# A change to a kernel

A Trainium2 kernel in raw Bass. Each change is traced through the code before it is run; then its result is given, and at the end why.

## The inputs

The reference program's inputs, by name, type and shape:

~~~text
x: float32 [8, 64, 512]
ctx_2048: float32 [8, 1601, 512]
L0_xattn_ln_w: float32 [512]
L0_xattn_ln_b: float32 [512]
L0_xattn_wq: float32 [2048, 512]
L0_xattn_wq_scale: float32 []
L0_xattn_q_in_scale: float32 [512]
L0_xattn_wqx: float32 [2048, 512]
L0_xattn_wqx_scale: float32 []
L0_xattn_qx_in_scale: float32 [512]
L0_xattn_wk: float32 [1024, 512]
L0_xattn_wk_scale: float32 []
L0_xattn_k_in_scale: float32 [512]
L0_xattn_wv: float32 [1024, 512]
L0_xattn_wv_scale: float32 []
L0_xattn_v_in_scale: float32 [512]
L0_xattn_w_kv_x: float32 [2048, 512]
L0_xattn_qln_w: float32 [128]
L0_xattn_qln_b: float32 [128]
L0_xattn_kln_w: float32 [128]
L0_xattn_kln_b: float32 [128]
L0_xattn_qxln_w: float32 [128]
L0_xattn_qxln_b: float32 [128]
L0_xattn_kxln_w: float32 [128]
L0_xattn_kxln_b: float32 [128]
L0_xattn_wproj: float32 [512, 4096]
L0_xattn_proj_w_scale: float32 []
L0_xattn_proj_in_scale: float32 []
L0_xattn_proj_smooth: float32 [4096]
L0_attn_gamma: float32 [512]
L0_attn_beta: float32 [512]
L0_attn_W1: float32 [128, 512]
L0_attn_b1: float32 [128]
L0_attn_W2: float32 [64, 128]
L0_attn_b2: float32 [64]
L0_attn_W3: float32 [1, 64]
L0_attn_b3: float32 [1]
L0_attn_Wqkv: float32 [192, 512]
L0_attn_bqkv: float32 [192]
L0_attn_Wout: float32 [512, 64]
L0_attn_bout: float32 [512]
L0_ffn_w1: float32 [2048, 512]
L0_ffn_b1: float32 [2048]
L0_ffn_w2: float32 [512, 2048]
L0_ffn_b2: float32 [512]
~~~

## The kernel

This version passes the check below. Parts that the changes do not touch are left out, as marked.

~~~python
from contextlib import ExitStack
import concourse.bass as bass
from concourse import mybir
P = 128
F32 = mybir.dt.float32
F32R = mybir.dt.float32r
BF16 = mybir.dt.bfloat16
FP8 = mybir.dt.float8e4
ALU = mybir.AluOpType
ACTF = mybir.ActivationFunctionType
AX = mybir.AxisListType
EPS = 1e-5
# ... lines 13 to 32 left out
class Core:
# ... lines 34 to 36 left out
        self.PE, self.DVE, self.ACT, self.POOL, self.SP = nc.tensor, nc.vector, nc.scalar, nc.gpsimd, nc.sync
# ... lines 38 to 46 left out
    def sb(self, stack, name, shape, dt=F32):
        return stack.enter_context(self.nc.sbuf_tensor(name, shape, dt))
    def ps(self, stack, name, shape):
        return stack.enter_context(self.nc.psum_tensor(name, shape, F32))
    def sem(self, name):
        return self.stack.enter_context(self.nc.semaphore(name))
# ... lines 53 to 73 left out
    def load_constants(self):
# ... lines 75 to 78 left out
        self.ACT.activation(self.warm[:], self.minus_half[:, 0:1], ACTF.Copy)
        for eng in (self.PE, self.ACT):
            eng.wait_ge(self.const_in, 16)
class Norm:
# ... lines 83 to 86 left out
        core = self.c
# ... lines 88 to 91 left out
    def vector_stats(self, t, src):
        V = self.c.DVE
        V.bn_stats(self.stats[:, t, :], src[:, t, :]).then_inc(self.stat_done, 1)
        V.wait_ge(self.stat_done, 2 * t + 1)
        V.bn_aggr(self.mv[:, t, :], self.stats[:, t, :]).then_inc(self.stat_done, 1)
    def vector_apply(self, t, src, dst):
        V = self.c.DVE
        V.wait_ge(self.root_done, 2 * (t // 2) + 2)
        V.tensor_scalar(dst[:, t, :], src[:, t, :], self.mv[:, t, 0:1], self.rstd[:, t:t + 1],
                        ALU.subtract, ALU.mult).then_inc(self.out_done, 1)
    def gpsimd(self, pair):
        G = self.c.POOL
        two = slice(2 * pair, 2 * pair + 2)
        G.wait_ge(self.stat_done, 4 * pair + 4)
        G.tensor_scalar(self.ve[:, two], self.mv[:, two, 1], 1.0 + EPS, EPS * EPS, ALU.mult, ALU.add).then_inc(self.root_done, 1)
        G.wait_ge(self.root_done, 2 * pair + 1)
        G.tensor_tensor(self.rstd[:, two], self.ve[:, two], self.c.minus_half[:, 0:2], ALU.pow).then_inc(self.root_done, 1)
class Features:
# ... lines 110 to 113 left out
    def tensor(self, t, src, banks):
        PE = self.c.PE
        for c in range(4):
            mm = PE.transpose(banks[c][:, t * P:(t + 1) * P], src[:, t, c * P:(c + 1) * P], self.c.ident[:])
            if t == 3:
                mm.then_inc(self.turned, 1)
    def scalar(self, c, dst, banks, scale, shift):
        A = self.c.ACT
        A.wait_ge(self.turned, c + 1)
        A.activation(dst[:, c, :], banks[c], ACTF.Identity, scale=self.c.col(scale, c),
                     bias=self.c.col(shift, c)).then_inc(self.even_moved, 1)
    def vector(self, c, dst, banks, scale, shift):
        V = self.c.DVE
# ... lines 127 to 129 left out
class Quant:
# ... lines 131 to 135 left out
        core, self.sets, self.tiles = self.c, sets, tiles
# ... lines 137 to 139 left out
    def scalar_scale(self, k, src, recip):
        A, s = self.c.ACT, k % self.sets
        after(A, self.lifted, k - self.sets + 1)
        for c in range(self.tiles):
            ins = A.activation(self.y[:, s, c, :], src[:, c, :], ACTF.Copy, scale=recip[:, c:c + 1])
# ... lines 145 to 147 left out
        A.activation(self.grid[:, s, :, :], self.y[:, s, :, :], ACTF.Abs, scale=2.0 ** 20).then_inc(self.sized, 1)
    def vector_round(self, k, dst):
        V, s = self.c.DVE, k % self.sets
# ... lines 151 to 158 left out
        V.tensor_tensor(dst, self.lift[:], grid, ALU.subtract).then_inc(self.done, 1)
class Context:
# ... lines 161 to 163 left out
        self.core = core
        dram, sem = core.dram, core.stage_sem
# ... lines 166 to 183 left out
        core, C = self.core, self.C
# ... lines 185 to 206 left out
    def load(self, whose, k):
        SP = self.core.SP
        src, staged, hi, lo = self.piece(whose, k)
        after(SP, self.piece_lo, whose * self.PIECES + k - self.RING + 1)
        SP.dma_start(staged, src).then_inc(self.piece_in[k % self.RING], 16)
    def high(self, whose, k):
        A = self.core.ACT
        src, staged, hi, lo = self.piece(whose, k)
# ... lines 215 to 221 left out
        A.activation(hi, staged, ACTF.Copy).then_inc(self.piece_hi, 1)
    def low(self, whose, k):
        V = self.core.DVE
        src, staged, hi, lo = self.piece(whose, k)
        V.wait_ge(self.piece_hi, whose * self.PIECES + k + 1)
        V.tensor_tensor(lo, staged, hi.bitcast(F32), ALU.subtract).then_inc(self.piece_lo, 1)
# ... lines 228 to 233 left out
        V = self.core.DVE
# ... lines 235 to 237 left out
    def split_wk(self, n):
# ... lines 239 to 251 left out
        G.tensor_tensor(lo, self.wk_raw[:], hi.bitcast(F32), ALU.subtract).then_inc(self.wk_split, 1)
# ... lines 253 to 259 left out
def attend(core, tail):
# ... lines 261 to 263 left out
    PE, V, A, G, SP = core.PE, core.DVE, core.ACT, core.POOL, core.SP
    dram, sem, ident = core.dram, core.stage_sem, core.ident
# ... lines 266 to 271 left out
    with ExitStack() as stack:
        def sb(name, shape, dt=F32):
            return core.sb(stack, name, shape, dt)
# ... lines 275 to 407 left out
        def tensor():
# ... lines 409 to 461 left out
            def item(i):
# ... lines 463 to 580 left out
            for i in range(4, ITEMS):
                item(i)
# ... lines 583 to 655 left out
        def vector():
            def keys_low(n, j):
# ... lines 658 to 660 left out
                V.tensor_tensor(kx_lo[:, n % 2, c0:c0 + w], kx_ps[:, u, 0:w],
                                kx_hi[:, n % 2, c0:c0 + w].bitcast(F32), ALU.subtract).then_inc(kx_split, 1)
            def weights_low(n, c):
# ... lines 664 to 668 left out
                V.scalar_tensor_tensor(w_lo[n % 2][:, c, :], w_raw[:, n % 2, c, :], w_sc[:, 4 * sc + c:4 * sc + c + 1],
                                       w_hi[n % 2][:, c, :].bitcast(F32), ALU.mult, ALU.subtract).then_inc(lo_done, 1)
# ... lines 671 to 696 left out
            def query_low(m):
                V.wait_ge(q_high, m + 1)
                after(V, scored, 4 * m)
                V.scalar_tensor_tensor(q_lo[:], q_f[:], core.col("kxln_w"), q_hi[:].bitcast(F32), ALU.mult,
                                       ALU.subtract).then_inc(q_split, 1)
# ... lines 702 to 720 left out
            def prob_low(n, t):
# ... lines 722 to 724 left out
                V.tensor_tensor(pt_lo[0:rows, t % 2, 0:cols], t_ps[0:rows, t % 2, 0:cols],
                                pt_hi[0:rows, t % 2, 0:cols].bitcast(F32), ALU.subtract).then_inc(pt_split, 1)
# ... lines 727 to 734 left out
            def own_less_maximum(u):
# ... lines 736 to 740 left out
                V.tensor_tensor(own_p[:].rearrange("p (b j) -> p b j", b=2), s3,
                                own_mx[:].unsqueeze(2).broadcast_to([P, 2, 64]), ALU.subtract).then_inc(own_less, 1)
# ... lines 743 to 754 left out
            def round_outputs(u):
# ... lines 756 to 762 left out
                V.tensor_tensor(o_cat[:], o_res[:], o_grid[:], ALU.subtract).then_inc(o_rounded, 1)
# ... lines 764 to 772 left out
            def ternary_make(k):
                w = k // 16
                V.wait_ge(t_lower, k + 1)
                V.scalar_tensor_tensor(t_raw[k % 2], t_raw[k % 2], t_thr[:, 0, w:w + 1], t_below[:, k % 2, :], ALU.is_ge,
                                       ALU.subtract).then_inc(t_made, 1)
# ... lines 778 to 838 left out
            for n in range(-1, N):
# ... lines 840 to 861 left out
                if v:
                    V.wait_ge(ut_high, n + 1)
                    V.tensor_tensor(ut[:, :, 1, :], t_ps[:, 0, :].rearrange("p (i r) -> p i r", i=C),
                                    ut[:, :, 0, :].bitcast(F32), ALU.subtract).then_inc(ut_split, 1)
# ... lines 866 to 924 left out
        def scalar():
            def keys_high(n, j):
# ... lines 927 to 931 left out
                A.activation(kx_hi[:, n % 2, c0:c0 + w], kx_ps[:, u, 0:w], ACTF.Copy).then_inc(kx_high, 1)
                after(A, ssq_done, n)
                A.activation(sq[:, j, 0:w], kx_ps[:, u, 0:w], ACTF.Square).then_inc(squared, 1)
            def squares_out(n):
                A.wait_ge(ssq_done, n + 1)
                after(A, col_in, 16 * n)
                A.activation(ssq_sb[:, 0:WIDE], ssq_ps[:, 0:WIDE], ACTF.Copy, scale=1.0 / P).then_inc(ssq_moved, 1)
# ... lines 939 to 941 left out
            def weights_high(n, c):
# ... lines 943 to 947 left out
                A.activation(w_hi[n % 2][:, c, :], w_raw[:, n % 2, c, :], ACTF.Copy,
# ... lines 949 to 953 left out
            def prob_high(n, t):
# ... lines 955 to 958 left out
                A.activation(pt_hi[0:rows, t % 2, 0:cols], t_ps[0:rows, t % 2, 0:cols], ACTF.Copy).then_inc(pt_high, 1)
            def own_queries(u):
                A.wait_ge(own_turned, u + 1)
                after(A, own_scored, u)
                A.activation(own_qT[:].rearrange("p b h s -> p h b s"),
                             ssq_ps[:, 0:2 * P].rearrange("p (h b s) -> p h b s", h=2, b=2), ACTF.Identity,
                             scale=core.col("qln_w"), bias=core.col("qln_b")).then_inc(own_q_moved, 1)
                A.activation(own_kT[:], ssq_ps[:, 2 * P:3 * P], ACTF.Identity, scale=core.col("kln_w"),
                             bias=core.col("kln_b")).then_inc(own_k_moved, 1)
            def own_prob(u):
# ... lines 969 to 971 left out
                for b2 in range(2):
                    half = slice(64 * b2, 64 * b2 + 64)
                    A.activation(own_pT[half, b2, :], ssq_ps[half, 0:P], ACTF.Copy).then_inc(own_p_moved, 1)
            def own_exponentials(u):
                A.wait_ge(own_less, u + 1)
                A.activation(own_p[:], own_p[:], ACTF.Exp, scale=SCALE).then_inc(own_exped, 1)
            def scale_outputs(u):
# ... lines 979 to 983 left out
                for h in range(4):
                    part = slice(64 * (h % 2), 64 * (h % 2) + 64)
                    A.activation(o_y[:, h // 2, part], o_res[:, h // 2, part], ACTF.Copy,
                                 scale=recip_o[:, head + h:head + h + 1])
                for h in range(2):
                    part = slice(64 * h, 64 * h + 64)
                    ins = A.activation(o_y[:, 2:4, part], o_res[:, 2:4, part], ACTF.Copy,
# ... lines 991 to 994 left out
                A.activation(o_grid[:], o_y[:], ACTF.Abs, scale=2.0 ** 20).then_inc(o_sized, 1)
            def ternary_sum(k):
                A.wait_ge(t_in[k % 2], 16 * (k // 2 + 1))
                A.activation(t_raw[k % 2], t_raw[k % 2], ACTF.Abs,
# ... lines 999 to 1010 left out
            for i in range(ITEMS):
# ... lines 1012 to 1031 left out
                if t < 3:
                    A.wait_ge(product_done, i + 1)
                    after(A, out_stored[t], stored_before(n))
                    A.activation(out_sb[:, t, :], mm_ps[t], ACTF.Copy).then_inc(out_act, 1)
            A.wait_ge(product_done, ITEMS)
            for n in range(-1, N):
# ... lines 1038 to 1050 left out
                if v:
# ... lines 1052 to 1054 left out
                    A.activation(u_sb[:], u_ps[:], ACTF.Copy, scale=inv_sum[:, 0:1]).then_inc(u_moved, 1)
# ... lines 1056 to 1061 left out
                    A.activation(ut[:, :, 0, :], t_ps[:, 0, :].rearrange("p (i r) -> p i r", i=C), ACTF.Copy).then_inc(ut_high, 1)
# ... lines 1063 to 1065 left out
                if s:
                    A.wait_ge(bias_set, n + 2)
                    after(A, inv_done, n + 1)
                    A.activation(prob[:, 0:SK], prob[:, 0:SK], ACTF.Exp, bias=exp_bias[:, 0:1], scale=SCALE,
# ... lines 1070 to 1094 left out
        def gpsimd():
# ... lines 1096 to 1103 left out
            def split_wv(n):
# ... lines 1105 to 1109 left out
                G.tensor_tensor(wv_lo[:], wv_raw[:], wv_hi[:].bitcast(F32), ALU.subtract).then_inc(wv_split, 1)
            def query_norm(m):
# ... lines 1112 to 1120 left out
                G.tensor_scalar(q_n[:], q_nat[:, m % 2, :], q_mv[:, 0:1], q_rs[:], ALU.subtract, ALU.mult).then_inc(q_normed, 1)
# ... lines 1122 to 1126 left out
            def own_norm(u):
# ... lines 1128 to 1134 left out
                for k in range(3):
                    part = own_in_sb[:, u % 2, k * P:(k + 1) * P]
                    ins = G.tensor_scalar(part, part, own_mv[:, k, 0:1], own_rs[:, k:k + 1], ALU.subtract, ALU.mult)
# ... lines 1138 to 1156 left out
            for pair in range(2):
                norm.gpsimd(pair)
# ... lines 1159 to 1198 left out
        def sync():
# ... lines 1200 to 1275 left out
            def load_ternary(k, again):
                w, i = divmod(k, 16)
                if w == 0:
                    src = dram["ffn_w1T"][P * (i // 4):P * (i // 4) + P, 512 * (i % 4):512 * (i % 4) + 512]
                else:
                    src = dram["ffn_w2T"][P * i:P * i + P, :]
# ... lines 1282 to 1288 left out
                SP.dma_start(t_raw[k % 2], src).then_inc(t_in[k % 2], 16)
# ... lines 1290 to 1400 left out
class TileNorm:
# ... lines 1402 to 1406 left out
        core, tag = self.c, self.tag
        self.stats, self.mv = core.sb(stack, f"tstats_{tag}", [P, 4, 6]), core.sb(stack, f"tmv_{tag}", [P, 4, 2])
        self.ve, self.rstd = core.sb(stack, f"tve_{tag}", [P, 4]), core.sb(stack, f"trstd_{tag}", [P, 4])
    def vector_stats(self, t, src):
        V = self.c.DVE
        V.bn_stats(self.stats[:, t, :], src[:, t, :]).then_inc(self.stat_done, 1)
        V.wait_ge(self.stat_done, t + 1)
        V.bn_aggr(self.mv[:, t, :], self.stats[:, t, :]).then_inc(self.mv_done, 1)
    def vector_apply(self, t, src, dst):
        V = self.c.DVE
        V.wait_ge(self.rstd_done, t + 1)
        V.tensor_scalar(dst[:, t, :], src[:, t, :], self.mv[:, t, 0:1], self.rstd[:, t:t + 1],
                        ALU.subtract, ALU.mult).then_inc(self.out_done, 1)
# ... lines 1420 to 1425 left out
class TwiceNorm(TileNorm):
# ... lines 1427 to 1431 left out
        core, tag = self.c, self.tag
        self.we, self.both = core.sb(stack, f"twe_{tag}", [P, 4]), core.sb(stack, f"tboth_{tag}", [P, 4])
    def vector_apply_twice(self, t, src, dst):
        V = self.c.DVE
        V.wait_ge(self.both_done, 2 * t + 2)
        V.tensor_scalar(dst[:, t, :], src[:, t, :], self.mv[:, t, 0:1], self.both[:, t:t + 1],
                        ALU.subtract, ALU.mult).then_inc(self.twice_done, 1)
# ... lines 1439 to 1454 left out
        def sb(name, shape):
            return self.c.sb(stack, name, shape)
# ... lines 1457 to 1477 left out
        V = self.c.DVE
        V.wait_ge(self.acc_done, t + 1)
        V.scalar_tensor_tensor(self.x2[:, t, :], self.sums[t], self.psc[:, 0:1], self.x_sb[:, t, :], ALU.mult,
                               ALU.add).then_inc(self.x2_done, 1)
        V.wait_ge(self.x2_done, t + 2)
        self.norm.vector_stats(t, self.x2)
    def rows(self, t):
        self.norm.vector_apply_twice(t, self.x2, self.y)
    def kept_rows(self, t):
        self.norm.vector_apply(t, self.x2, self.xln)
class Projection:
    ORDER = (0, 1, 4, 5, 2, 6, 3, 7)
    def __init__(self, core, acc_done):
        self.c, self.acc_done = core, acc_done
        sem = core.sem
        self.o_stored = sem("o_stored")
        self.cat_in, self.w_in = [sem(f"cat_in{i}") for i in range(4)], [sem("wp_in0"), sem("wp_in1")]
        self.high_done, self.low_done = sem("wp_high"), sem("wp_low")
        self.part_done = sem("proj_part")
    def place_more(self, stack):
        sb = self.c.sb
        self.catq = [None, None] + [sb(stack, f"catq{i}", [P, 4, 512], F32R) for i in (2, 3)]
        self.w_hi = [None, None, sb(stack, "wp_hi2", [P, 4, 512], F32R)]
        self.w_lo = [None, None, sb(stack, "wp_lo2", [P, 4, 512], F32R)]
    def place(self, stack):
        sb = self.c.sb
        self.w_raw = sb(stack, "wp_raw", [P, 2, 4, 512])
        for i in range(2):
            self.catq[i] = sb(stack, f"catq{i}", [P, 4, 512], F32R)
            self.w_hi[i] = sb(stack, f"wp_hi{i}", [P, 4, 512], F32R)
            self.w_lo[i] = sb(stack, f"wp_lo{i}", [P, 4, 512], F32R)
    def load_weights(self, k):
        SP, b = self.c.SP, self.ORDER[k]
        after(SP, self.low_done, k - 1)
        SP.dma_start(self.w_raw[:, k % 2, :, :],
                     self.c.dram["wprojT"][512 * b:512 * b + 512, :].rearrange("(f d) o -> d f o", d=P)
                     ).then_inc(self.w_in[k % 2], 16)
    def load_heads(self, k):
        SP, b = self.c.SP, self.ORDER[k]
        SP.wait_ge(self.o_stored, 48 * (26 + 2 * b if b < 4 else 25 + b))
        after(SP, self.part_done, k - 3)
        SP.dma_start(self.catq[k % 4][:].bitcast(F32),
                     self.c.dram["cat"][4 * b:4 * b + 4, :, :].rearrange("f d s -> d f s")).then_inc(self.cat_in[k % 4], 16)
    def high(self, k):
        A = self.c.ACT
        A.wait_ge(self.w_in[k % 2], 16 * (k // 2 + 1))
        after(A, self.part_done, k - 2)
        A.activation(self.w_hi[k % 3][:], self.w_raw[:, k % 2, :, :], ACTF.Copy).then_inc(self.high_done, 1)
    def low(self, k):
        V = self.c.DVE
        V.wait_ge(self.high_done, k + 1)
        V.tensor_tensor(self.w_lo[k % 3][:], self.w_raw[:, k % 2, :, :], self.w_hi[k % 3][:].bitcast(F32),
                        ALU.subtract).then_inc(self.low_done, 1)
    def products(self, k, t, bank):
        PE = self.c.PE
        if t == 0:
            PE.wait_ge(self.cat_in[k % 4], 16 * (k // 4 + 1))
            PE.wait_ge(self.low_done, k + 1)
        for f in range(4):
            PE.matmul(bank, self.catq[k % 4][:, f, t * P:(t + 1) * P], self.w_hi[k % 3][:, f, :],
                      start=(k == 0 and f == 0), stop=False)
            mm = PE.matmul(bank, self.catq[k % 4][:, f, t * P:(t + 1) * P], self.w_lo[k % 3][:, f, :],
                           start=False, stop=(k == 7 and f == 3))
        if k == 7:
            mm.then_inc(self.acc_done, 1)
        elif t == 3:
            mm.then_inc(self.part_done, 1)
def sparse_attention(core, tail, x3, xn, norm3, w1, w1_in):
    nc, dram, ident = core.nc, core.dram, core.ident
    PE, V, A, G, SP = core.PE, core.DVE, core.ACT, core.POOL, core.SP
    sem = core.sem
    TOPK = 6
    with ExitStack() as stack:
        def sb(name, shape, dt=F32):
            return core.sb(stack, name, shape, dt)
        s_ps = core.ps(stack, "s_ps_d", [P, 4, 512])
        sim_ps = core.ps(stack, "sim_ps_d", [P, 512])
        b_ps = core.ps(stack, "b_ps_d", [P, 2, 512])
        v_ps = core.ps(stack, "v_ps_d", [P, 512])
        x2, xln, y, yT = tail.x2, tail.xln, tail.y, sb("yT_d", [P, 4, 512])
        wh, wqkv, bqkv, w2, wout = tail.wh, tail.wqkv, tail.bqkv, tail.w2, tail.wout
        rankmat, offdiag = sb("rankmat_r", [P, P], F32R), tail.offdiag
# ... lines 1560 to 1572 stand in the diff
        mx, sm, inv = sb("mx_d", [P, P]), sb("sm_d", [P, P]), sb("inv_d", [P, P])
        mixed_sb, ao, aoT = sb("mixed_d", [P, P, 2]), sb("ao_d", [P, 4, 64]), sb("aoT_d", [64, 512])
        d_in = tail.d_in
        y_turned, y_moved, h_done, qkv_done = sem("y_turned"), sem("y_moved"), sem("h_done"), sem("qkv_done")
        h_moved, qkv_moved, zeroed, w3_set = sem("h_moved"), sem("qkv_moved"), sem("d_zeroed"), sem("w3_set")
        pair_less, relu_done = sem("pair_less"), sem("pair_relu")
# ... lines 1579 to 1584 stand in the diff
        res_done, x3_done = sem("res_done"), sem("x3_done")
        gather_banks = [s_ps[:, t, :] for t in range(4)] + [b_ps[:, t, :] for t in range(2)]
        def tensor():
            def turn_rows(t):
                PE.wait_ge(tail.norm.twice_done, t + 1)
                after(PE, y_moved, t)
                for c in range(4):
                    mm = PE.transpose(s_ps[:, 2, c * P:(c + 1) * P], y[:, t, c * P:(c + 1) * P], ident[:])
                mm.then_inc(y_turned, 1)
            def hidden(t):
                if t == 0:
                    PE.wait_ge(d_in, 16 * 7)
                PE.wait_ge(y_moved, t + 1)
                after(PE, h_moved, 2 * (t - 1))
                cols = slice(t * P, (t + 1) * P)
                for c in range(4):
                    mm = PE.matmul(s_ps[:, t % 2, cols], wh[:, c, :], yT[:, c, cols], start=(c == 0), stop=(c == 3))
                mm.then_inc(h_done, 1)
            proj, sums = tail.proj, tail.sums
            PE.wait_ge(proj.cat_in[3], 16 * 2)
            PE.wait_ge(proj.low_done, 8)
            for t in range(2):
                proj.products(6, t, sums[t])
                proj.products(7, t, sums[t])
            turn_rows(0)
            proj.products(6, 2, sums[2])
            hidden(0)
            proj.products(7, 2, sums[2])
            turn_rows(1)
            proj.products(6, 3, sums[3])
            hidden(1)
            proj.products(7, 3, sums[3])
            turn_rows(2)
            hidden(2)
            def last_layer(group):
                PE.wait_ge(even_moved, 2 * group + 2)
                PE.wait_ge(odd_moved, 2 * group + 2)
                PE.wait_ge(w3_set, 3)
                after(PE, sim_moved, group - 1)
                for c in range(4):
                    mm = PE.matmul((sim_ps, v_ps)[group % 2][32 * c:32 * c + 32, :], w3b[:],
                                   pair2[:, (4 * group + c) % 8, :], start=True, stop=True)
                mm.then_inc(sim_done, 1)
            def token_rows(t, c):
                out = s_ps[:, 3 - t // 2, 192 * (t % 2):192 * (t % 2) + 192]
                PE.matmul(out, yT[:, c, t * P:(t + 1) * P], wqkv[:, c, :], start=(c == 0), stop=False)
                if c == 3:
                    if t == 0:
                        PE.wait_ge(zeroed, 4)
                    mm = PE.matmul(out, one_row[0:1, :], bqkv[0:1, :], start=False, stop=True)
                    if t % 2:
                        mm.then_inc(qkv_done, 1)
            for item in range(32):
                after(PE, (even_moved, odd_moved)[item % 2], item // 2)
                PE.wait_ge(relu_done, 2 * (item // 2) + 2)
                half = slice(8 * (item % 2), 8 * (item % 2) + 8)
                for b2 in range(2):
                    mm = PE.matmul(b_ps[64 * b2:64 * b2 + 64, item % 2, :], w2[:],
                                   pair1[:, item // 2 % SLOTS, b2, half, :].rearrange("p i j -> p (i j)"),
                                   start=True, stop=True)
                mm.then_inc(pair_done, 1)
                if item == 1:
# ... lines 1647 to 1656 stand in the diff
                    token_rows(t, c)
            PE.wait_ge(topk_step, 12)
            PE.wait_ge(sim_moved, 8)
            for k in range(4):
                mm = PE.transpose(sim_ps[:, k * P:(k + 1) * P], mask[:, k, :], ident[:])
            mm.then_inc(mask_turned, 1)
            PE.wait_ge(mask_moved, 1)
# ... lines 1664 to 1676 stand in the diff
                mm = PE.transpose((sim_ps, v_ps)[k // 2][0:64, k % 2 * P:(k % 2 + 1) * P], ao[:, k, :], ident[:])
                if k % 2:
                    mm.then_inc(ao_turned, 1)
            for t in range(4):
                PE.wait_ge(ao_moved, t // 2 + 1)
                PE.matmul(s_ps[:, t, :], aoT[:, t * P:(t + 1) * P], wout[:], start=True, stop=True).then_inc(out_done, 1)
        def vector():
            def first_layer(unit):
                k, q = divmod(unit, 4)
                V.wait_ge(h_moved, 2 * k + 2)
                after(V, pair_done, 2 * (unit - SLOTS) + 2)
                for b2 in range(2):
                    b, i0 = 2 * k + b2, 16 * q
                    V.tensor_tensor(pair1[:, unit % SLOTS, b2, :, :],
                                    hTb[:, b * 64 + i0:b * 64 + i0 + 16].unsqueeze(2).broadcast_to([P, 16, 64]),
                                    hT[:, b * 64:(b + 1) * 64].unsqueeze(1).broadcast_to([P, 16, 64]),
                                    ALU.subtract).then_inc(pair_less, 1)
            V.wait_ge(tail.x_in, 16)
            for t in range(3):
                tail.residual(t)
                tail.rows(t)
                tail.kept_rows(t)
            first_layer(0)
            tail.residual(3)
            first_layer(1)
            tail.rows(3)
            first_layer(2)
            tail.kept_rows(3)
            for item in range(0, 32, 2):
                V.wait_ge(pair_done, item + 1)
                after(V, sim_done, item // 4 - 1)
                V.tensor_scalar(pair2[:, item % 8, :], b_ps[:, 0, :], core.col("b2"), 0.0, ALU.add,
                                ALU.max).then_inc(even_moved, 1)
                if item // 2 + AHEAD < 16:
                    first_layer(item // 2 + AHEAD)
            V.wait_ge(tail.norm.out_done, 4)
            V.tensor_tensor(xln[:], xln[:], x2[:], ALU.add).then_inc(res_done, 1)
            V.wait_ge(core.late_in, 16)
            V.wait_ge(res_done, 1)
            V.tensor_tensor(xln[:], xln[:], core.row("bout").unsqueeze(1).broadcast_to([P, 4, 512]),
                            ALU.add).then_inc(res_done, 1)
            V.wait_ge(sim_spread[0], 16 * 8)
            V.wait_ge(sim_spread[1], 16 * 8)
            V.tensor_tensor(sim2[:, :, 0:64], sim2[:, :, 0:64], offdiag[:].unsqueeze(1).broadcast_to([P, 4, 64]),
                            ALU.mult).then_inc(topk_step, 1)
            V.wait_ge(topk_step, 1)
            for k in range(4):
                V.max(top[:, k, :], sim2[:, k, 0:64]).then_inc(topk_step, 1)
            V.wait_ge(topk_step, 5)
            V.memset(top[:, :, TOPK:8], -BIG).then_inc(topk_step, 1)
            V.wait_ge(topk_step, 6)
            for k in range(4):
                V.match_replace(picked[:, k, :], top[:, k, :], sim2[:, k, :], BIG).then_inc(topk_step, 1)
            V.wait_ge(topk_step, 10)
            V.wait_ge(zeroed, 3)
            for b2 in range(2):
                hr = slice(64 * b2, 64 * b2 + 64)
                V.tensor_scalar(mask[hr, :, hr], picked[hr, :, 0:64], BIG, 1.0, ALU.is_equal, ALU.mult).then_inc(topk_step, 1)
            def one_hot(t):
                V.tensor_scalar(hot[:, t, :], v_ps[:], t - 99.0, 1.0, ALU.is_equal, ALU.mult).then_inc(hot_done, 1)
            def multiply(t):
# ... lines 1738 to 1743 stand in the diff
            one_hot(1)
            for t in range(TOPK):
                if t + 2 < TOPK:
                    one_hot(t + 2)
                multiply(t)
            V.wait_ge(multiplied, TOPK)
            V.tensor_tensor(sc[:], prod[:, :, :, 0], prod[:, :, :, 1], ALU.add).then_inc(s_step, 1)
            V.wait_ge(s_step, 1)
            V.tensor_tensor(half[:, :, 0:P], sc[:, 0:3, :], sc[:, 3:6, :], ALU.max).then_inc(s_step, 1)
            V.wait_ge(s_step, 2)
            V.tensor_tensor(mx[:], half[:, 0, 0:P], half[:, 1, 0:P], ALU.max).then_inc(s_step, 1)
            V.wait_ge(s_step, 3)
            V.tensor_tensor(mx[:], mx[:], half[:, 2, 0:P], ALU.max).then_inc(s_step, 1)
            V.wait_ge(s_step, 4)
            V.tensor_tensor(sc[:], sc[:], mx[:].unsqueeze(1).broadcast_to([P, TOPK, P]), ALU.subtract).then_inc(s_step, 1)
            V.wait_ge(s_exp, 1)
            V.tensor_tensor(sc[:, 0:3, :], prob[:, 0:3, :], prob[:, 3:6, :], ALU.add).then_inc(s_step, 1)
            V.tensor_tensor(prod[:, 0:4, :, :].rearrange("p t x d -> p (t x) d"),
                            s_ps[:].rearrange("p t (x f) -> p (t x) f", f=4)[:, :, 2:4],
                            prob[:, 0:4, :].rearrange("p t x -> p (t x)").unsqueeze(2).broadcast_to([P, 4 * P, 2]),
                            ALU.mult).then_inc(s_step, 1)
            V.wait_ge(s_step, 6)
            V.tensor_tensor(sm[:], sc[:, 0, :], sc[:, 1, :], ALU.add).then_inc(s_step, 1)
            V.tensor_tensor(prod[:, 4:6, :, :].rearrange("p t x d -> p (t x) d"),
                            b_ps[:].rearrange("p t (x f) -> p (t x) f", f=4)[:, :, 2:4],
                            prob[:, 4:6, :].rearrange("p t x -> p (t x)").unsqueeze(2).broadcast_to([P, 2 * P, 2]),
                            ALU.mult).then_inc(s_step, 1)
            V.wait_ge(s_step, 8)
            V.tensor_tensor(sm[:], sm[:], sc[:, 2, :], ALU.add).then_inc(s_step, 1)
            rank = prod[:].rearrange("p t x d -> p t (x d)")
            V.wait_ge(s_step, 9)
            V.tensor_tensor(half[:], rank[:, 0:3, :], rank[:, 3:6, :], ALU.add).then_inc(s_step, 1)
            V.wait_ge(s_step, 10)
            V.reciprocal(inv[:], sm[:]).then_inc(s_step, 1)
            mixed = mixed_sb[:].rearrange("p x d -> p (x d)")
            V.wait_ge(s_step, 11)
            V.tensor_tensor(mixed, half[:, 0, :], half[:, 1, :], ALU.add).then_inc(s_step, 1)
            V.wait_ge(s_step, 13)
            V.tensor_tensor(mixed, mixed, half[:, 2, :], ALU.add).then_inc(s_step, 1)
            V.wait_ge(s_step, 14)
            V.tensor_tensor(ao[:].rearrange("p k (h d) -> p (k h) d", d=2), mixed_sb[:],
                            inv[:].unsqueeze(2).broadcast_to([P, P, 2]), ALU.mult).then_inc(ao_done, 1)
            def residual(t):
                V.wait_ge(out_done, t + 1)
                V.tensor_tensor(x3[:, t, :], s_ps[:, t, :], xln[:, t, :], ALU.add).then_inc(x3_done, 1)
                V.wait_ge(x3_done, t + 1)
                norm3.vector_stats(t, x3)
            V.wait_ge(res_done, 2)
            residual(0)
            for t in range(4):
                if t < 3:
                    residual(t + 1)
                norm3.vector_apply(t, x3, xn)
        def scalar():
            def move_rows(t):
                A.wait_ge(y_turned, t + 1)
                for c in range(4):
                    ins = A.activation(yT[:, c, t * P:(t + 1) * P], s_ps[:, 2, c * P:(c + 1) * P], ACTF.Identity,
                                       scale=core.col("gamma", c), bias=core.col("beta", c))
                ins.then_inc(y_moved, 1)
            def move_hidden(t):
                cols = slice(t * P, (t + 1) * P)
                A.wait_ge(h_done, t + 1)
                A.activation(hTb[:, cols], s_ps[:, t % 2, cols], ACTF.Identity, bias=core.col("b1")).then_inc(h_moved, 1)
                A.activation(hT[:, cols], s_ps[:, t % 2, cols], ACTF.Copy).then_inc(h_moved, 1)
            def first_layer(unit):
                for b2 in range(2):
                    part = pair1[:, unit % SLOTS, b2, :, :]
                    A.wait_ge(pair_less, 2 * unit + b2 + 1)
                    A.activation(part, part, ACTF.Relu).then_inc(relu_done, 1)
            def last_layer(group):
                A.wait_ge(sim_done, group + 1)
                after(A, sim_spread[group % 2], 32 * (group // 2))
                A.activation(simx[:, group % 2, :], (sim_ps, v_ps)[group % 2][:], ACTF.Identity,
                             bias=core.row("b3")).then_inc(sim_moved, 1)
            A.wait_ge(d_in, 16 * 7)
            A.wait_ge(tail.norm.twice_done, 1)
            A.activation(rankmat[:], tail.rankmat[:], ACTF.Copy).then_inc(w3_set, 1)
            move_rows(0)
            A.wait_ge(zeroed, 1)
            for b2 in range(2):
                hr = slice(64 * b2, 64 * b2 + 64)
                A.activation(w3b[hr, b2:b2 + 1], core.col("w3")[hr, :], ACTF.Copy).then_inc(w3_set, 1)
            move_hidden(0)
            for t in (1, 2):
                move_rows(t)
                move_hidden(t)
                first_layer(t - 1)
            first_layer(2)
            for item in range(1, 32, 2):
                A.wait_ge(pair_done, item + 1)
                after(A, sim_done, item // 4 - 1)
                A.activation(pair2[:, item % 8, :], b_ps[:, 1, :], ACTF.Relu, bias=core.col("b2")).then_inc(odd_moved, 1)
                if item == 1:
                    move_rows(3)
                if item == 3:
# ... lines 1840 to 1852 stand in the diff
            A.wait_ge(s_step, 5)
            A.activation(prob[:], sc[:], ACTF.Exp, scale=2.0 ** -0.5).then_inc(s_exp, 1)
            for i in range(2):
                A.wait_ge(ao_turned, i + 1)
                A.activation(aoT[:, 2 * i * P:2 * (i + 1) * P], (sim_ps, v_ps)[i][0:64, 0:2 * P],
                             ACTF.Copy).then_inc(ao_moved, 1)
        def gpsimd():
            tail.norm.gpsimd(0)
            G.memset(w3b[:], 0.0).then_inc(zeroed, 1)
            G.memset(sim2[:], -BIG).then_inc(zeroed, 1)
            G.memset(mask[:], 0.0).then_inc(zeroed, 1)
            G.memset(one_row[:], 1.0).then_inc(zeroed, 1)
            for t in range(1, 4):
                tail.norm.gpsimd(t)
            for t in range(4):
                norm3.gpsimd(t)
        def sync():
            SP.wait_ge(tail.acc_done, 4)
            SP.wait_ge(tail.norm.twice_done, 1)
            SP.dma_start(w1[:].bitcast(F32), dram["w_t"][0:16, :, :].rearrange("k p o -> p k o")).then_inc(w1_in, 16)
            SP.wait_ge(zeroed, 2)
            for group in range(8):
                k, i0 = group // 2, 32 * (group % 2)
                SP.wait_ge(sim_moved, group + 1)
                for b2 in range(2):
                    SP.dma_start(sim2[64 * b2 + i0:64 * b2 + i0 + 32, k, 0:64],
                                 simx[b2:b2 + 97:32, group % 2, :].rearrange("c (i j) -> c i j", j=64)
                                 ).then_inc(sim_spread[group % 2], 16)
            SP.wait_ge(ao_done, 1)
        tensor()
        vector()
        scalar()
        gpsimd()
        sync()
def ternary_ffn(core, x3, xn, norm3, w1, w1_in):
    dram = core.dram
    PE, V, A, G, SP = core.PE, core.DVE, core.ACT, core.POOL, core.SP
    sem = core.sem
    RING = 3
    with ExitStack() as stack:
        def sb(name, shape, dt=F32):
            return core.sb(stack, name, shape, dt)
        h_ps = core.ps(stack, "h_ps_e", [P, RING, 512])
        o_ps = core.ps(stack, "o_ps_e", [P, 4, 512])
        w2 = sb("w2t", [P, 16, 512], F32R)
        out = sb("out_e", [P, 4, 512])
        x_hi, x_lo = sb("xhi_e", [P, 4, 512], F32R), sb("xlo_e", [P, 4, 512], F32R)
        h = sb("h_e", [P, RING, 512])
        h_hi, h_lo = sb("hhi_e", [P, RING, 512], F32R), sb("hlo_e", [P, RING, 512], F32R)
        banks = [h_ps[:, 0, :], h_ps[:, 1, :]]
        w2_in = [sem(f"w2_in{q}") for q in range(4)]
        x_turned, x_high, x_split, hidden_done, gelu_done = sem("x_turned"), sem("x_high"), sem("x_split"), sem("hidden_done"), sem("gelu_done")
        h_high, h_split, part_done = sem("h_high"), sem("h_split"), sem("ffn_part")
        res_done, out_ready, stored = sem("ffn_res"), sem("out_ready"), sem("out_stored")
        def tensor():
            def hidden(f):
                after(PE, gelu_done, f - RING + 1)
                for c in range(4):
                    PE.matmul(h_ps[:, f % RING, :], w1[:, 4 * c + f // 4, f % 4 * P:f % 4 * P + P], x_hi[:, c, :], start=(c == 0), stop=False)
                    mm = PE.matmul(h_ps[:, f % RING, :], w1[:, 4 * c + f // 4, f % 4 * P:f % 4 * P + P], x_lo[:, c, :], start=False,
                                   stop=(c == 3))
                mm.then_inc(hidden_done, 1)
            for t in range(4):
                PE.wait_ge(norm3.out_done, t + 1)
                after(PE, x_split, t - 1)
                for c in range(4):
                    mm = PE.transpose(banks[t % 2][:, c * P:(c + 1) * P], xn[:, t, c * P:(c + 1) * P], core.ident[:])
                mm.then_inc(x_turned, 1)
            PE.wait_ge(w1_in, 16)
            PE.wait_ge(x_split, 4)
            hidden(0)
            hidden(1)
            for f in range(16):
                if f + 2 < 16:
                    hidden(f + 2)
                PE.wait_ge(h_split, f + 1)
                PE.wait_ge(w2_in[f // 4], 16)
                for t in range(4):
                    PE.matmul(o_ps[:, t, :], h_hi[:, f % RING, t * P:(t + 1) * P], w2[:, f, :], start=(f == 0), stop=False)
                    mm = PE.matmul(o_ps[:, t, :], h_lo[:, f % RING, t * P:(t + 1) * P], w2[:, f, :], start=False,
                                   stop=(f == 15))
                mm.then_inc(part_done, 1)
        def vector():
            def hidden(f):
# ... lines 1937 to 1940 left out
                V.tensor_tensor(h_lo[:, f % RING, :], h[:, f % RING, :], h_hi[:, f % RING, :].bitcast(F32),
                                ALU.subtract).then_inc(h_split, 1)
            for t in range(4):
                V.wait_ge(x_high, t + 1)
                cols = slice(t * P, (t + 1) * P)
                V.tensor_tensor(x_lo[:, :, cols], banks[t % 2].rearrange("p (c s) -> p c s", c=4),
                                x_hi[:, :, cols].bitcast(F32), ALU.subtract).then_inc(x_split, 1)
# ... lines 1948 to 1956 left out
        def scalar():
            for t in range(4):
                A.wait_ge(x_turned, t + 1)
                A.activation(x_hi[:, :, t * P:(t + 1) * P], banks[t % 2].rearrange("p (c s) -> p c s", c=4),
                             ACTF.Copy).then_inc(x_high, 1)
            for f in range(16):
                A.wait_ge(hidden_done, f + 1)
                after(A, h_split, f - RING + 1)
                A.activation(h[:, f % RING, :], h_ps[:, f % RING, :], ACTF.Gelu, bias=core.col("ffn_b1", f)).then_inc(gelu_done, 1)
# ... lines 1966 to 1984 left out
        core = Core(nc, stack, dram)
# ... lines 1986 to 1999 left out
def kernel(**inputs):
# ... lines 2001 to 2048 left out
    for name, v in arrays.items():
        v = ins[f"in_{name}"] = np.ascontiguousarray(v)
        dram[name] = nc.dram_tensor(f"in_{name}", v.shape, F32, kind="ExternalInput").ap()
    for name, shape in (("qx_rows", (B * 64, 2048)), ("own_rows", (B * 64, 4096)), ("rstd", (B, 8, 13 * P)), ("cat", (32, P, 512)),
                        ("wk_s", (2, 8, P, 512)), ("wv_s", (2, 8, P, 512)), ("w_t", (32, P, 512))):
        dram[name] = nc.dram_tensor(f"scratch_{name}", shape, F32, kind="Internal").ap()
    dram["out"] = nc.dram_tensor("out_dram", (B * 64, E), F32, kind="ExternalOutput").ap()
# ... lines 2056 to 2058 left out
~~~

## The check

Each version is built for the chip and then run in the instruction-level simulator with its race detector on. The run must end, and the outputs must be finite and agree with the reference within bounds. A version can fail by a data race, a semaphore race, a deadlock, NaN or inf, wrong values, a read of memory that it has not written, or a refusal by the build. The simulator fills memory that was never written with NaN and refuses most reads of bytes that still belong to an earlier tile.

## Change 1, to the kernel above

~~~diff
--- before.py
+++ after.py
@@ -1560,13 +1560,14 @@
         w3b, one_row = sb("w3b_d", [P, 32]), sb("one_row", [P, P])
         hT, hTb = sb("hT", [P, 512]), sb("hTb", [P, 512])
         sim2, mask = sb("sim2", [P, 4, 72]), sb("mask", [P, 4, P])
-        q_sb, kv = sb("q_d", [P, 4, 64]), sb("kv_d", [P, 4, P])
+        q_sb, kv_hi = sb("q_d", [P, 4, 64]), sb("kv_hi", [P, 4, P], F32R)
+        kv_lo = sb("kv_lo", [P, 4, P], F32R)
         SLOTS, AHEAD = 6, 3
         pair2, simx = sb("pair2", [P, 8, 512]), sb("simx", [P, 2, 512])
         picked, top = sb("picked", [P, 4, 72]), sb("top", [P, 4, 8])
         with ExitStack() as inner:
             pair1 = core.sb(inner, "pair1", [P, SLOTS, 2, 16, 64])
-        maskT, hot = sb("maskT", [P, 512], F32R), sb("hot", [P, TOPK, 512])
+        maskT, hot = sb("maskT", [P, 512], F32R), sb("hot", [P, TOPK, 512], F32R)
         prod = sb("prod_d", [P, TOPK, P, 2])
         half = sb("half_d", [P, 3, 2 * P])
         sc, prob = sb("sc_d", [P, TOPK, P]), sb("prob_d", [P, TOPK, P])
@@ -1579,6 +1580,7 @@
         pair_done, even_moved, odd_moved = sem("pair2_done"), sem("pair2_even"), sem("pair2_odd")
         sim_done, sim_moved, sim_spread = sem("sim_done"), sem("sim_moved"), [sem("sim_in0"), sem("sim_in1")]
         topk_step, mask_turned, mask_moved, ranked = sem("topk_step"), sem("mask_turned"), sem("mask_moved"), sem("ranked")
+        kv_low = sem("kv_low")
         hot_done, gathered, multiplied = sem("hot_done"), sem("gathered"), sem("multiplied")
         s_step, s_exp, ao_done = sem("s_step"), sem("s_exp"), sem("ao_done")
         ao_turned, ao_moved, out_done = sem("ao_turned"), sem("ao_moved"), sem("s_out")
@@ -1647,10 +1649,11 @@
                     turn_rows(3)
                 if item == 3:
                     hidden(3)
-                if item % 4 == 1 and item > 4:
+                if item % 4 == 1 and 4 < item < 28:
                     last_layer(item // 4 - 1)
                 if 8 <= item < 24 and item % 2 == 0:
                     token_rows((item - 8) // 8, (item - 8) // 2 % 4)
+            last_layer(6)
             last_layer(7)
             for t in range(2, 4):
                 for c in range(4):
@@ -1664,13 +1667,15 @@
             PE.wait_ge(w3_set, 3)
             PE.matmul(v_ps[:], rankmat[:], maskT[:], start=True, stop=True).then_inc(ranked, 1)
             PE.wait_ge(qkv_moved, 4)
+            PE.wait_ge(kv_low, 2)
             PE.wait_ge(even_moved, 16)
             PE.wait_ge(odd_moved, 16)
             for t in range(TOPK):
                 PE.wait_ge(hot_done, t + 1)
                 for k in range(4):
-                    mm = PE.matmul(gather_banks[t][:, k * P:(k + 1) * P], hot[:, t, k * P:(k + 1) * P], kv[:, k, :],
-                                   start=True, stop=True)
+                    out = gather_banks[t][:, k * P:(k + 1) * P]
+                    PE.matmul(out, hot[:, t, k * P:(k + 1) * P], kv_hi[:, k, :], start=True, stop=False)
+                    mm = PE.matmul(out, hot[:, t, k * P:(k + 1) * P], kv_lo[:, k, :], start=False, stop=True)
                 mm.then_inc(gathered, 1)
             PE.wait_ge(ao_done, 1)
             for k in range(4):
@@ -1738,6 +1743,11 @@
                 V.wait_ge(gathered, t + 1)
                 V.tensor_tensor(prod[:, t, :, :], gather_banks[t].rearrange("p (x f) -> p x f", f=4)[:, :, 0:2],
                                 q_sb[:].rearrange("p k (h d) -> p (k h) d", d=2), ALU.mult).then_inc(multiplied, 1)
+            for pair in range(2):
+                src = s_ps[:, 3 - pair, 0:384].rearrange("p (k e) -> p k e", k=2)
+                V.wait_ge(qkv_moved, 2 * pair + 1)
+                V.tensor_tensor(kv_lo[:, 2 * pair:2 * pair + 2, :], src[:, :, 64:192],
+                                kv_hi[:, 2 * pair:2 * pair + 2, :].bitcast(F32), ALU.subtract).then_inc(kv_low, 1)
             V.wait_ge(ranked, 1)
             V.wait_ge(qkv_moved, 4)
             one_hot(0)
@@ -1840,13 +1850,14 @@
                     move_hidden(3)
                 if item // 2 + AHEAD < 16:
                     first_layer(item // 2 + AHEAD)
-                if item % 4 == 1 and item > 4:
+                if item % 4 == 1 and 4 < item < 28:
                     last_layer(item // 4 - 1)
+            last_layer(6)
             last_layer(7)
             for pair in range(2):
                 A.wait_ge(qkv_done, pair + 1)
                 src = s_ps[:, 3 - pair, 0:384].rearrange("p (k e) -> p k e", k=2)
-                A.activation(kv[:, 2 * pair:2 * pair + 2, :], src[:, :, 64:192], ACTF.Copy).then_inc(qkv_moved, 1)
+                A.activation(kv_hi[:, 2 * pair:2 * pair + 2, :], src[:, :, 64:192], ACTF.Copy).then_inc(qkv_moved, 1)
                 A.activation(q_sb[:, 2 * pair:2 * pair + 2, :], src[:, :, 0:64], ACTF.Copy).then_inc(qkv_moved, 1)
             A.wait_ge(mask_turned, 1)
             A.activation(maskT[:], sim_ps[:], ACTF.Copy).then_inc(mask_moved, 1)
~~~

### Trace

1. Hunks in order.
   - Declarations: `kv` becomes `kv_hi` (F32R), and `kv_lo` [P, 4, P] F32R is added. `hot` becomes F32R.
   - Semaphore `kv_low` is added.
   - PE item loop: the `last_layer` condition becomes `4 < item < 28`, and `last_layer(6)` follows the loop.
   - PE gather: waits `kv_low` 2, then issues two matmuls per k (`kv_hi`, then `kv_lo`).
   - Vector: a two-trip loop reads `s_ps` banks 3 and 2 and `kv_hi`, and writes `kv_lo`.
   - ACT: the same `last_layer` move, and `kv_hi` is written in place of `kv`.

2. Declarations and memory. `kv` took 4·128·4 = 2048 bytes per partition; `kv_hi` and `kv_lo` take 4096, a growth of 2 KiB. `hot` keeps 6·512·4 = 12288 bytes.
   - `kv_lo` is placed before `pair1`, so it does not share `pair1`'s bytes. `maskT` and `hot` come after `inner` closes and may reuse them.
   - `pair1` is 6·2·16·64·4 = 49152 bytes. The tiles from `maskT` to `aoT` sum to 2048 + 12288 + 6144 + 3072 + 3072 + 3072 + 1536 + 1024 + 1024 + 2048 = 35328, so the peak is still set by `pair1`.
   - The full SBUF total and the semaphore count depend on left-out lines and cannot be formed.

3. Does the first `hot` write meet a live `pair1` read? `one_hot(0)` follows `V.wait_ge(ranked, 1)`. `ranked` comes from a matmul issued after the matmuls of all 32 items on PE, and the Trainium skill's TensorE page says matmuls complete in program order. ACT's Relu passes precede those matmuls through `relu_done`. The dtype change leaves this order intact.

4. PE `last_layer` move. The old code ran group 6 at item 29. The new condition admits items 5, 9, ..., 25, which are groups 0 to 5; then 6 and 7 run after the loop. ACT makes the same six calls and then 6 and 7, so all eight groups match.

5. Can the move deadlock the loop?
   - Vector items 28 and 30 use `after(V, sim_done, item // 4 - 1)`, which is 6 in both cases. ACT items 29 and 31 also need 6.
   - Groups 0 to 5 give exactly 6, the last at PE item 25.
   - PE item 30 needs `even_moved` 15 (items 0 to 28) and `relu_done` 32. Unit 15's Relu is issued at ACT item 25, since 12 + 3 = 15. Item 31 needs `odd_moved` 15, through item 29.
   - None of these needs group 6, so the loop runs out.

6. Are group 6's inputs still there? It reads `pair2` slots (24..27) % 8 = 0..3. Items 28 to 31 write slots 4 to 7, and no later item exists. Those writes replace items 20 to 23, which belong to group 5, covered by `sim_done` 6.

7. Banks for groups 6 and 7. Group 6 writes `sim_ps` after `sim_moved` 5, so group 4 has been copied. Group 7 writes `v_ps` after `sim_moved` 6, so group 5 has been copied. ACT group 6 then waits `sim_done` 7 and `sim_spread[0]` 32·3 = 96, met by groups 0, 2 and 4 at 32 each. SP waits `sim_moved` 7 and then 8, in group order. No cycle appears. The later mask transposes into `sim_ps` wait `sim_moved` 8.

8. ACT `kv_hi`. `qkv_moved` counts 1 (`kv_hi` pair 0), 2 (`q_sb` pair 0), 3 (`kv_hi` pair 1), 4 (`q_sb` pair 1). Vector waits `2 * pair + 1`, which is 1 and then 3: exactly the two `kv_hi` writes. The ScalarE queue is strict FIFO and the increment sits on the producing instruction. ACT alone increments this semaphore, so no other increment can satisfy the wait.

9. Vector operands. `src[:, :, 64:192]` is [P, 2, 128], as are `kv_hi` viewed as F32 and the output slice. One tensor input is in PSUM and one in SBUF. The Trainium skill's PSUM page allows at most one PSUM tensor input per Vector instruction, so the operand pair is legal. The subtraction leaves the part of the fp32 value that the F32R rounding dropped.

10. Do Vector and ACT meet on one PSUM bank? After count 1, ACT reads the same bank 3 for `q_sb` columns 0:64, and Vector may read bank 3 as well; after count 3 the same holds for bank 2.
   - Both are reads, so no byte is altered and a memory-order race has no writer. On silicon the PSUM page counts simultaneous reads as a collision, and no semaphore excludes the pair.
   - How far apart are they? Vector reaches this loop only after `sim_spread` 128 on both semaphores, meaning group 7's DMAs have landed (about 2 µs fixed cost), and after `topk_step` 10 with its max and match_replace instructions issued. ACT starts the two pairs directly after `last_layer(7)`, delayed only by the eight calls of `token_rows` 2 and 3.
   - ACT's four short copies should therefore finish well before. This is an unordered read pair, unlikely to overlap; it stays a residual risk.

11. Does PE write those banks during the Vector reads? `token_rows` 2 and 3 write bank 2; Vector's pair 0 reads bank 3. Pair 1 reads bank 2 after ACT, which waited `qkv_done` 2. The gather writes `s_ps` banks 0 to 3 only after `qkv_moved` 4 and `kv_low` 2, so both subtractions have ended.

12. Could `kv_low` deadlock? PE does the mask transposes and the rank matmul before waiting on `kv_low`. Vector's loop needs only `qkv_moved`, and ACT gives it before waiting `mask_turned`. Vector's `ranked` wait comes after its loop. The chain runs ACT, Vector, PE without a return edge.

13. Gather matmuls. For each k, `kv_hi` has start=True, stop=False, and `kv_lo` has start=False, stop=True, with the same 128 columns. First trip: columns 0:128 of `s_ps` bank 0. The next k's start clears the bank's bits but not its data, and the preceding group is already finished, so four sequential groups survive. Both operands are F32R, K = 128, M = 128, N = 128, within one bank. `hot` and `kv_lo` are written by Vector as F32R, and `kv_hi` by ACT as F32R.

14. Values and names. `hot` holds 0 or 1, exact after rounding, so each gather selects `kv_hi + kv_lo`, close to the fp32 `kv`. `gathered` is incremented on the last `kv_lo` matmul, after all eight. No use of the old `kv` remains in this function, and `out` and `src` are local names that shadow nothing needed.

15. Weighing. No certain fault was found. The riskiest new access is Vector's read of `s_ps` banks 3 and 2: the gather's overwrite is closed by `PE.wait_ge(kv_low, 2)`, while the same-bank read pair with ACT remains the small doubt, next to the 2 KiB and one semaphore that cannot be totalled. The forecast is a pass.

Verdict before the run: it passes the check (chance of passing: 87 in 100).

### Result

The version failed with a data race.

~~~text
PsumBankConflict: PSUM bank conflict (core 0): DVE READ(s_ps_d) and the earlier Activation READ(s_ps_d) both use PSUM bank 3, partitions 0-31, and nothing orders them: the earlier instruction is Activation instruction #1897 and engine DVE is only synchronized with Activation instructions through #1896.
Prior Instruction I-27222 : ACT Activation out=[dt.float32@q_d_set:[[256, 128], [1, 128]]] in=[dt.float32@s_ps_d_set+1536:[[2048, 128], [192, 2], [1, 64]], 0, 1, 0] func=ActivationFunctionType.Copy  update:S[qkv_moved]++1
Current Instruction I-26968 : DVE TensorTensor wait:S[qkv_moved]>=1 out=[dt.float32r@kv_lo_set:[[512, 128], [1, 256]]] in=[dt.float32@s_ps_d_set+1600:[[2048, 128], [192, 2], [1, 128]], dt.float32@kv_hi_set:[[512, 128], [1, 256]]] op=AluOpType.subtract  update:S[kv_low]++1
~~~

## Trying a fix

Step 10 found it: I-27222 is the `q_sb` copy that raises `qkv_moved` to 2, while I-26968 waits only for 1, both on bank 3. A repair must count that copy too; the same gap stands on bank 2, where 3 must become 4.

~~~diff
--- before.py
+++ after.py
@@ -1746,5 +1746,5 @@
             for pair in range(2):
                 src = s_ps[:, 3 - pair, 0:384].rearrange("p (k e) -> p k e", k=2)
-                V.wait_ge(qkv_moved, 2 * pair + 1)
+                V.wait_ge(qkv_moved, 2 * pair + 2)
                 V.tensor_tensor(kv_lo[:, 2 * pair:2 * pair + 2, :], src[:, :, 64:192],
                                 kv_hi[:, 2 * pair:2 * pair + 2, :].bitcast(F32), ALU.subtract).then_inc(kv_low, 1)
~~~

Counts 2 and 4 come from the last ACT read of bank 3 and of bank 2, so each subtraction follows both reads. ACT raises all four before it waits for `mask_turned`, so no cycle is added, and Vector already needs 4 right after the loop. No space or semaphore is added. What remains is a fault that the first one hid, in the split gather or its F32R operands; the printed waits show none. Chance of passing: 92 in 100.

The patched version passed the check.

The run confirms that waits of 2 and 4 close both read pairs within the check, with values in bounds; the version was not run on a chip. The patch cures the fault: each subtraction now follows ACT's last read of its bank. The printed code shows no other place to mend, and no run tested the `last_layer(6)` move alone.

## Why change 1 failed

The deciding rule comes from the message and the PSUM page of the Trainium skill: two engines touching one PSUM bank in the same 32-partition quadrant must be ordered, even when both only read.

The earlier kernel let ACT alone drain the token rows from these banks. Vector's later reads there follow `gathered`, and the gather follows `PE.wait_ge(qkv_moved, 4)`.

On a chip, the skill measured overlapping ScalarE and VectorE reads raising `PSUM_COLLISION` and mostly returning wrong data.

The trace in hindsight. Step 10 found the exact pair and then dismissed it: "Both are reads, so no byte is altered and a memory-order race has no writer". It even recalled that silicon counts such reads as a collision. It assumed that Vector's longer path (the `sim_spread` waits and the top-k work) made an overlap unlikely, but elapsed time orders nothing. Those waits reach back on ACT only through `last_layer(7)`, which is issued before the pair copies.

Step 8 was right that counts 1 and 3 cover the `kv_hi` writes, but the wait must also cover ACT's later read of the bank. Step 15 then carried the fault as a "small doubt" under a pass. The patched version changed that wait alone and passed, so steps 5, 7 and 12, which found no deadlock in the moved groups or in `kv_low`, held. The tile sum of 35328 bytes in step 2 recounts correctly.

To carry over. When a change gives a second engine an access to a PSUM bank, order it, in one direction or the other, against each access of the first engine to the same bank and 32-partition quadrant, reads included, and do not accept a likely time gap as an order.
